# A change to a kernel

A Trainium2 kernel in raw Bass. Each change is traced through the code before it is run; then its result is given, and at the end why.

## The inputs

From the reference program:

~~~python
kernel_name = 'mk_decoder_postln_d1_seqx_r4_c6a8c0'
~~~

The reference program's inputs, by name, type and shape:

~~~text
x: float32 [16, 128, 256]
ctx_1024: float32 [16, 128, 256]
L0_attn_w_q: float32 [256, 1024]
L0_attn_w_k: float32 [256, 1024]
L0_attn_w_v: float32 [256, 1024]
L0_attn_w_o: float32 [1024, 256]
L0_xattn_Wq: float32 [256, 1024]
L0_xattn_Wk: float32 [256, 1024]
L0_xattn_Wv: float32 [256, 1024]
L0_xattn_Wo: float32 [1024, 256]
L0_ffn_router_kernel_DE: float32 [256, 8]
L0_ffn_kernel_gating_EDF: float32 [8, 256, 512]
L0_ffn_kernel_up_EDF: float32 [8, 256, 512]
L0_ffn_kernel_down_EFD: float32 [8, 512, 256]
~~~

## The kernel

This version passes the check below. Parts that the changes do not touch are left out, as marked.

~~~python
from contextlib import ExitStack
import concourse.bass as bass
from concourse import mybir
ALU = mybir.AluOpType
ACT = mybir.ActivationFunctionType
AX = mybir.AxisListType
F32 = mybir.dt.float32
F32R = mybir.dt.float32r
BF16 = mybir.dt.bfloat16
P = 128
HEADS = 16
DH = 64
# ... lines 13 to 18 left out
PAIR = 2
# ... lines 20 to 22 left out
RING = 4
# ... lines 24 to 26 left out
class Count:
    def __init__(self, before, first, per):
        self.before, self.first, self.per = before, first, per
    def at(self, it, n):
        if isinstance(it, int) and it == 0:
            return self.before + n
        return it * self.per + (self.before + self.first - self.per + n)
def schedule(cross, first, last):
    slots = [[("Q", 1), ("K", 1)],
# ... lines 36 to 42 left out
    if not first:
        slots[OUT_SLOT] += [("OUT", 0), ("OUT", 1)] if cross else [("OUT", None)]
    if not last:
        slots[5] += [("XT", 0)] + ([("XT", 1)] if cross else [])
    if last:
        slots[6] = []
    return slots
def banked(cross, slots):
    full = [j for s in schedule(cross, False, False) for j in s]
    return [[(j, full.index(j) % 2) for j in s] for s in slots]
def hi_ops(job):
    return {"K": 2, "OUT": 0}.get(job[0], 1)
def attention_stage(nc, ctx, tag, cross, x_dram, kv_dram, w_sb, mask, ident, ident16, psum, sb_of, y_drams, w_ready,
                    each_pass_sync=None, each_pass_vector=None):
    NIT = x_dram.shape[0] // PAIR
    D = x_dram.shape[2]
    KT = D // P
# ... lines 60 to 64 left out
    def sem(name):
        return ctx.enter_context(nc.semaphore(f"{tag}_{name}"))
    x_in, kv_in, res_in = sem("x_in"), sem("kv_in"), sem("res_in")
    job_mm, job_hi, job_free = sem("job_mm"), sem("job_hi"), sem("job_free")
    scores_ready, max_ready, exp_done = sem("scores_ready"), sem("max_ready"), sem("exp_done")
    recip_ready, probs_ready = sem("recip_ready"), sem("probs_ready")
    tr_done, pt_hi_done, pt_lo_done = sem("tr_done"), sem("pt_hi_done"), sem("pt_lo_done")
    pv_done, o_hi_done, o_lo_done = sem("pv_done"), sem("o_hi_done"), sem("o_lo_done")
    var_ready, stats_ready, moments_ready, rstd_ready, y_ready, y_stored = (
        sem("var_ready"), sem("stats_ready"), sem("moments_ready"), sem("rstd_ready"), sem("y_ready"), sem("y_stored"))
# ... lines 75 to 77 left out
    T = sb_of
    wq_hi, wq_lo, wk_hi, wk_lo, wv_hi, wv_lo, wo_hi, wo_lo = w_sb
    job_bank, S, PT, OT = psum
# ... lines 81 to 87 left out
    raw_in = [x_in, kv_in]
    def passes(emit, epilogue, eng):
        emit(0, True, False)
        with eng.Fori(1, NIT - 1) as it:
# ... lines 92 to 112 left out
        before = {}
# ... lines 114 to 118 left out
    def sync_program(sp):
        def xt_jobs(i, first):
            return C_job.at(i, [n for row in numbered(first, False) for n, j, _ in row if j[0] == "XT"][-1] + 1)
        def load_x(i):
            sp.dma_start(raw[0][:, :, :], x_pairs[i]).then_inc(x_in, 16)
            if cross:
                sp.dma_start(raw[1][:, :, :], kv_pairs[i]).then_inc(kv_in, 16)
        def store_y_load_res(i):
            sp.wait_ge(y_ready, i * PAIR)
            for y in y_pairs:
                sp.dma_start(y[i - 1], T["y_out"][:, :, :]).then_inc(y_stored, 16)
            sp.wait_ge(y_stored, i * STORED)
            sp.dma_start(T["x_res"][:, :, :], x_pairs[i]).then_inc(res_in, 16)
        def also(i):
            if each_pass_sync is not None:
                each_pass_sync(sp, i)
        load_x(0)
        sp.dma_start(T["x_res"][:, :, :], x_pairs[0]).then_inc(res_in, 16)
        sp.wait_ge(job_mm, len(PRE) - 2)
        load_x(1)
        sp.wait_ge(job_mm, xt_jobs(0, True))
# ... lines 140 to 143 left out
        with sp.Fori(2, NIT - 1) as i:
            sp.wait_ge(job_mm, xt_jobs(i - 1, False))
# ... lines 146 to 150 left out
        sp.wait_ge(y_ready, NIT * PAIR)
        for y in y_pairs:
            sp.dma_start(y[NIT - 1], T["y_out"][:, :, :]).then_inc(y_stored, 16)
        sp.wait_ge(y_stored, NIT * STORED)
    def tensor_program(pe):
        weight_of = {("Q", 0): 1, ("K", 0): 2, ("V", 0, 0): 3, [j for j in full if j[0] == "OUT"][0]: 4}
        def job_matmuls(job, bank, it, xt_of):
# ... lines 158 to 161 left out
            if kind == "XT":
                src, n = job[1], xt_of
                pe.wait_ge(raw_in[src], 16 * n + 16)
                for k in range(KT):
                    for b in range(PAIR):
                        mm = pe.transpose(ps[:, (k * PAIR + b) * P:(k * PAIR + b + 1) * P],
                                          raw[src][:, b, k * P:(k + 1) * P], ident[:, :])
                return mm
            if kind in "QK":
# ... lines 171 to 173 left out
                for c in range(CHUNKS):
                    cols = slice((g * CHUNKS + c) * P, (g * CHUNKS + c + 1) * P)
                    n = 0
                    for k in range(KT):
                        for w, t in terms(w_hi, w_lo, t_hi, t_lo):
                            mm = pe.matmul(ps[:, c * PAIR * P:(c + 1) * PAIR * P], w[:, k, cols], t[:, k, :],
                                           start=(n == 0), stop=(n == 3 * KT - 1))
                            n += 1
                return mm
            if kind == "V":
                _, b, half = job
                t_hi, t_lo = xT[1]
                n = 0
                for k in range(KT):
                    for t, w in terms(t_hi, t_lo, wv_hi, wv_lo):
                        mm = pe.matmul(ps[:, :], t[:, k, b * P:(b + 1) * P], w[:, k, half * 512:(half + 1) * 512],
                                       start=(n == 0), stop=(n == 3 * KT - 1))
                        n += 1
                return mm
            bs = range(PAIR) if job[1] is None else [job[1]]
            NC = GROUPS * CHUNKS
            for at, b in enumerate(bs):
                n = 0
                for c in range(NC):
                    for o, w in terms(T["oT_hi"], T["oT_lo"], wo_hi, wo_lo):
                        mm = pe.matmul(ps[:, at * D:(at + 1) * D], o[:, c, b, :], w[:, c, :],
                                       start=(n == 0), stop=(n == 3 * NC - 1))
                        n += 1
            return mm
        def qk(it, k):
# ... lines 204 to 207 left out
            if not (isinstance(it, int) and it == 0 and k < 2):
                pe.wait_ge(exp_done, C_unit.at(it, k - 1))
            for c in range(CHUNKS):
                out = S[k % 2][:, c * 2 * P:(c + 1) * 2 * P]
                n = 0
                for q, kk in terms(T["qT_hi"], T["qT_lo"], T["kT_hi"], T["kT_lo"]):
                    mm = pe.matmul(out, q[:, g % 2, c, b, :],
# ... lines 215 to 217 left out
                if not cross:
                    mm = pe.matmul(out, ident16[:, :], mask[:, :], start=False, stop=True)
            mm.then_inc(scores_ready, 1)
        def K_jobs(it):
            first, last = (isinstance(it, int) and it == 0), (isinstance(it, int) and it == NIT - 1)
            out = {0: C_job.at(it, 0)}
            for row in numbered(first, last):
                for n, j, _ in row:
# ... lines 226 to 228 left out
        def transposes(it, k):
            pe.wait_ge(probs_ready, C_unit.at(it, k + 1))
            if not (isinstance(it, int) and it == 0 and k < 2):
                pe.wait_ge(pt_lo_done, C_unit.at(it, k - 1))
            for h in range(UNIT_HEADS):
                mm = pe.transpose(PT[k % 2][:, h * P:(h + 1) * P], T["probs"][:, k % RING, h, :], ident[:, :])
            mm.then_inc(tr_done, 1)
        def pv(it, k):
            g, b = divmod(k % UNITS, PAIR)
            pe.wait_ge(pt_lo_done, C_unit.at(it, k + 1))
            if not (isinstance(it, int) and it == 0 and k < 2):
                pe.wait_ge(o_lo_done, C_unit.at(it, k - 1))
            if k in (0, 1, UNITS // 2, UNITS // 2 + 1):
                first, last = (isinstance(it, int) and it == 0), (isinstance(it, int) and it == NIT - 1)
                n = [n for row in numbered(first, last) for n, j, _ in row
                     if j == ("V", b, k // (UNITS // 2))][0]
                pe.wait_ge(job_free, C_job.at(it, n + 1))
            for c in range(CHUNKS):
                cols = slice((g * CHUNKS + c) * P, (g * CHUNKS + c + 1) * P)
                n = 0
                for v, p in terms(T["v_hi"], T["v_lo"], T["pT_hi"], T["pT_lo"]):
                    mm = pe.matmul(OT[k % 2][:, c * 2 * P:(c + 1) * 2 * P], v[:, b, cols],
# ... lines 251 to 253 left out
            mm.then_inc(pv_done, 1)
        def run_job(it, n, job, bank, before, pre_xt=None):
# ... lines 256 to 304 left out
    def job_dst(job):
# ... lines 306 to 311 left out
        if kind == "V":
            _, b, half = job
# ... lines 314 to 317 left out
    def scalar_program(act):
# ... lines 319 to 330 left out
        def exp(it, k):
            act.wait_ge(max_ready, C_unit.at(it, k + 1))
            if not (isinstance(it, int) and it == 0 and k < RING):
# ... lines 334 to 339 left out
        def pt_hi(it, k):
            act.wait_ge(tr_done, C_unit.at(it, k + 1))
            if not (isinstance(it, int) and it == 0 and k < 2):
# ... lines 343 to 375 left out
    def vector_program(dve):
# ... lines 377 to 387 left out
        def out_part(job, bank, jobs_done, pair):
            bs = list(range(PAIR)) if job[1] is None else [job[1]]
            dve.wait_ge(job_mm, jobs_done)
            dve.wait_ge(res_in, 16 * pair + 16)
            dve.tensor_tensor(T["y_sum"][:, bs[0]:bs[-1] + 1, :],
                              job_bank[bank][:, 0:len(bs) * D].rearrange("p (b d) -> p b d", d=D),
                              T["x_res"][:, bs[0]:bs[-1] + 1, :], ALU.add).then_inc(job_free, 1)
# ... lines 395 to 405 left out
        def neg_max(it, k):
            dve.wait_ge(scores_ready, C_unit.at(it, k + 1))
            dve.tensor_reduce(T["neg_max"][:, k % RING, :], S[k % 2][:, :].rearrange("p (h t) -> p h t", t=P),
                              AX.X, ALU.max, negate=True).then_inc(max_ready, 1)
        def recip(it, k):
            dve.wait_ge(exp_done, C_unit.at(it, k + 1))
            if not (isinstance(it, int) and it == 0 and k < RING):
# ... lines 413 to 462 left out
        def ln_count(it):
            first, last = False, (isinstance(it, int) and it == NIT - 1)
            n = [n for row in numbered(first, last) for n, j, _ in row if j[0] == "OUT"][-1]
# ... lines 466 to 484 left out
    def gpsimd_program(pool):
# ... lines 486 to 490 left out
        def rstd(pair):
            pool.wait_ge(moments_ready, pair * PAIR + PAIR)
            pool.tensor_tensor(T["var_eps"][:, :], T["mv"][:, :, 1], T["eps"][:, :], ALU.add).then_inc(var_ready, 1)
# ... lines 494 to 513 left out
def build(nc, args, out):
    (x, ctxt, a_wq, a_wk, a_wv, a_wo, c_wq, c_wk, c_wv, c_wo, router, w_gate, w_up, w_down) = args
    B, S, D = x.shape
    KT = D // P
    E = HEADS * DH
    NX, _, F = w_gate.shape
    FT = F // P
# ... lines 521 to 526 stand in the diff
    assert B // PAIR == NX and P == S
    x1 = nc.dram_tensor("x1_scratch", (B, S, D), F32).ap()
    x2 = nc.dram_tensor("x2_scratch", (TOK + P, D), F32).ap()
    acc = nc.dram_tensor("acc_scratch", (TOK + P, D), F32).ap()
    slots = nc.dram_tensor("slots_scratch", (TILES * P, META), F32).ap()
    with ExitStack() as ctx:
        def sb(name, shape, dt=F32, stack=ctx):
            return stack.enter_context(nc.sbuf_tensor(name, shape, dt))
        def sem(name):
            return ctx.enter_context(nc.semaphore(name))
        T = {}
        for n in ("x_raw", "c_raw", "x_res", "y_sum", "y_out"):
            T[n] = sb(n, [P, PAIR, D])
        T["neg_max"] = sb("neg_max", [P, RING, UNIT_HEADS])
        T["row_sum"] = sb("row_sum", [P, RING, UNIT_HEADS])
        T["row_inv"] = sb("row_inv", [P, RING, UNIT_HEADS])
        T["bn"] = sb("bn", [P, PAIR, 6])
        T["mv"] = sb("mv", [P, PAIR, 2])
        for n in ("rstd", "var_eps", "minus_half", "eps"):
            T[n] = sb(n, [P, PAIR])
        ident = sb("ident", [P, P])
        ident16 = sb("ident16", [P, P], BF16)
        mask = sb("mask", [P, 2 * P], BF16)
        absmax = sb("absmax", [P, NX, 2])
        def table(name, *shape, dt=F32, stack=ctx):
            return sb(name, [P, *shape], dt, stack)
        wr = table("router_w", KT, NX)
        e_of = table("e_of", NX)
        tie = table("tie", NX)
        below = table("below", NX, NX)
        edges = table("edges", NT)
        tile_no = table("tile_no", TILES)
        earlier = table("earlier", P, dt=BF16)
        ones16 = table("ones16", P, dt=BF16)
# ... lines 561 to 567 stand in the diff
        cmp8 = table("cmp8", NX, NX)
        slot_f = [table(f"slot_f{i}", NT) for i in range(2)]
# ... lines 570 to 576 stand in the diff
            "wmax", "wall", "w_exp", "w_inv", "w_scale", "act_inv"))
        fbn, fmv = table("fbn", 4, 6), table("fmv", 4, 2)
        fvar, frstd, f_half = table("fvar", 4), table("frstd", 4), table("f_half", 4)
        att = ExitStack()
        for n in ("xT", "cT"):
            for part in ("hi", "lo"):
                T[f"{n}_{part}"] = sb(f"{n}_{part}", [P, KT, PAIR * P], F32R, att)
        for part in ("hi", "lo"):
            T[f"qT_{part}"] = sb(f"qT_{part}", [P, 2, CHUNKS, PAIR, P], F32R, att)
            T[f"kT_{part}"] = sb(f"kT_{part}", [P, 2, CHUNKS, PAIR, 2, P], F32R, att)
            T[f"v_{part}"] = sb(f"v_{part}", [P, PAIR, E], F32R, att)
            T[f"pT_{part}"] = sb(f"pT_{part}", [P, 2, UNIT_HEADS, P], F32R, att)
            T[f"oT_{part}"] = sb(f"oT_{part}", [P, E // P, PAIR, P], F32R, att)
        T["probs"] = sb("probs", [P, RING, UNIT_HEADS, P], F32, att)
        raw_w = [sb(f"raw_{n}", [P, KT * E], F32, att) for n in WEIGHT_NAMES]
        w_sb = []
        for n, (a, b) in zip(WEIGHT_NAMES, [(KT, E)] * 3 + [(E // P, D)]):
            w_sb += [sb(f"{n}_hi", [P, a, b], F32R, att), sb(f"{n}_lo", [P, a, b], F32R, att)]
        scan_w = sb("scan_w", [P, 2, KT, F], F32, att)
        att.close()
# ... lines 597 to 604 stand in the diff
        lg, pr, sub, one1, one2, tmp8, tmp8b = (table(n, NT, NX, stack=late) for n in (
            "lg", "pr", "sub", "one1", "one2", "tmp8", "tmp8b"))
        both16 = table("both16", NT, NX, dt=BF16, stack=late)
        pad = [table(f"pad{i}", NT // 2 + NT, NX, stack=late) for i in range(2)]
# ... lines 609 to 622 stand in the diff
        w_in = [[sem(f"{tag}_{n}_in") for n in WEIGHT_NAMES] for tag in ("self", "cross")]
        w_hi_done, w_ready = sem("w_hi_done"), sem("w_ready")
        consts, zeroed, k_zeroed = sem("consts"), sem("zeroed"), sem("k_zeroed")
# ... lines 626 to 632 stand in the diff
        chain, exp1_in, exp1, exp2_in, exp2 = sem("chain"), sem("exp1_in"), sem("exp1"), sem("exp2_in"), sem("exp2")
        picked, ranks, slots_ready, plan_ready = sem("picked"), sem("ranks"), sem("slots_ready"), sem("plan_ready")
# ... lines 635 to 641 stand in the diff
        f_in, f_stats, f_mom, f_var, f_rstd, f_done, f_out = (
            sem("f_in"), sem("f_stats"), sem("f_mom"), sem("f_var"), sem("f_rstd"), sem("f_done"), sem("f_out"))
        def scan_load(sp, i):
            if not (isinstance(i, int) and i == 0):
                sp.wait_ge(scan_done, i)
            for n, w in enumerate((w_gate, w_up)):
                sp.dma_start(scan_w[:, n, :, :], w[i].rearrange("(k p) f -> p k f", p=P)).then_inc(scan_in, 16)
        def scan_max(dve, i):
            dve.wait_ge(scan_in, 32 * i + 32)
            dve.wait_ge(k_zeroed, 2)
            dve.tensor_reduce(absmax[:, i, :] if isinstance(i, int) else
                              absmax[:, bass.ds(i, 1), :].rearrange("p a b -> p (a b)"),
                              scan_w[:, :, :, :].rearrange("p n k f -> p n (k f)"), AX.X, ALU.max,
                              apply_absolute_value=True).then_inc(scan_done, 1)
        self_att = attention_stage(nc, ctx, "self", False, x, x, w_sb, mask, ident, ident16, psum, T, [x1],
                                   (w_ready, 0), scan_load, scan_max)
        cross_att = attention_stage(nc, ctx, "cross", True, x1, ctxt, w_sb, mask, ident, ident16, psum, T,
                                    [t[0:TOK, :].rearrange("(b p) d -> b p d", p=S) for t in (x2, acc)],
                                    (w_ready, 4))
        pe_end_self, pe_end_cross = self_att[5]["pe"], cross_att[5]["pe"]
        def load_weights(eng, ws, w_in):
            for n, w in enumerate(ws):
                k = KT if n < 3 else E // P
                eng.dma_start(raw_w[n][:, :].rearrange("p (k n) -> p k n", k=k),
# ... lines 666 to 673 left out
        def split_lo(dve, stage, n):
            dve.wait_ge(w_hi_done, stage * 4 + n + 1)
            dve.scalar_tensor_tensor(flat(w_sb[2 * n + 1]), raw_w[n][:, :], DH ** -0.5 if n == 0 else 1.0,
                                     flat(w_sb[2 * n]).bitcast(F32), ALU.mult, ALU.subtract).then_inc(w_ready, 1)
        def experts2(t, e):
            return t[:, e, :, :].rearrange("p k n -> p (k n)")
# ... lines 680 to 687 stand in the diff
            load_weights(sp, (a_wq, a_wk, a_wv, a_wo), w_in[0])
            sp.dma_start(wr[:, :, :], router.rearrange("(k p) e -> p k e", p=P)).then_inc(wr_in, 16)
            self_att[0](sp)
            cross_att[0](sp)
            sp.wait_ge(*pe_end_cross)
            sp.dma_start(rows2[:, :, :], x2[0:TOK, :].rearrange("(t p) d -> p t d", p=P)).then_inc(rows_in, 16)
            for e in range(NX):
                if e >= 2:
                    sp.wait_ge(raw_lo, 3 * (e - 1))
# ... lines 697 to 704 stand in the diff
            NC = NT // 4
            for c in range(NC + 1):
                if c < NC:
                    if c >= 2:
                        sp.wait_ge(f_done, 4 * (c - 1))
                    sp.dma_start(fin_in[c % 2][:, :, :], fin_src[c]).then_inc(f_in, 16)
                    sp.wait_ge(f_in, 16 * (c + 1))
                if c >= 1:
                    sp.wait_ge(f_done, 4 * c)
                    if c >= 2:
                        sp.wait_ge(f_out, 16 * (c - 1))
                    sp.dma_start(fin_dst[c - 1], fin_out[(c - 1) % 2][:, :, :]).then_inc(f_out, 16)
            sp.wait_ge(f_out, 16 * NC)
        @block.gpsimd
        def _(pool):
            pool.memset(ident[:, :], 0.0).then_inc(zeroed, 1)
# ... lines 721 to 723 left out
            for m in (ident, ident16):
# ... lines 725 to 748 left out
            for t, pattern, base, per_partition in (
                    (e_of[:, :], [[1, NX]], 0, 0), (tie[:, :], [[-1, NX]], NX, 0),
                    (edges[:, :], [[P, NT]], 0, 0), (tile_no[:, :], [[1, TILES]], 0, 0),
                    (unused[:, :, 1].bitcast(I32), [[0, TILES]], TOK, 1),
                    (meta[0][:, :, 1].bitcast(I32), [[P, NT]], 0, 1),
                    (meta[1][:, :, 1].bitcast(I32), [[P, NT]], 0, 1)):
                pool.iota(t, pattern, base=base, channel_multiplier=per_partition,
                          allow_small_or_imprecise_dtypes=True).then_inc(tables_pool, 1)
                n += 1
                pool.wait_ge(tables_pool, n)
            for t, v in ((below[:, :, :], 1.0), (earlier[:, :], 1.0), (ones16[:, :], 1.0), (zero_row[:, :], 0.0), (unused[:, :, 0], 0.0),
                         (f_half[:, :], -0.5)):
# ... lines 761 to 766 stand in the diff
                               pattern=[[1, P]], channel_multiplier=-1).then_inc(tables_pool, 1)
            n += 2
            pool.wait_ge(tables_pool, n)
            pool.dma_start(slots.rearrange("(j p) c -> p j c", p=P), unused[:, :, :]).then_inc(unused_out, 16)
            pool.dma_start(x2[TOK:TOK + P, :], zero_row[:, :]).then_inc(unused_out, 16)
            pool.dma_start(acc[TOK:TOK + P, :], zero_row[:, :]).then_inc(unused_out, 16)
# ... lines 773 to 775 left out
            pool.partition_all_reduce(wall[:, :], wmax[:, :], P, bass.bass_isa.ReduceOp.max).then_inc(max_all, 1)
            cross_att[4](pool)
            pool.wait_ge(unused_out, 48)
            for which in range(2):
                pool.wait_ge(slots_ready, which + 1)
                for t in range(NT):
                    pool.indirect_dma_start(out=slots, out_offset=bass.IndirectOffsetOnAxis(
# ... lines 783 to 804 stand in the diff
                pool.wait_ge(y_sb, j + 1)
# ... lines 806 to 823 stand in the diff
        @block.scalar
        def _(act):
            split_hi(act, 0)
            self_att[2](act)
            act.wait_ge(*pe_end_self)
            split_hi(act, 1)
            cross_att[2](act)
            act.wait_ge(*pe_end_cross)
            for c in range(NCH):
                for k in range(KT):
                    act.wait_ge(x2T_mm, c * KT + k + 1)
                    if c >= 2 and k == 0:
                        act.wait_ge(log_mm, c - 1)
                    act.activation(x2T[c % 2][:, k, :], psum[0][k][:, :], ACT.Copy).then_inc(x2T_sb, 1)
            act.wait_ge(exp1_in, 1)
            act.activation(pr[:, :, :], sub[:, :, :], ACT.Exp).then_inc(exp1, 1)
# ... lines 840 to 886 stand in the diff
                dve.memset(T[f"kT_{part}"][:, :, :, :, :, :].rearrange("p a c b h t -> p (a c b h t)").bitcast(F32),
                           0.0).then_inc(k_zeroed, 1)
            dve.wait_ge(k_zeroed, 2)
            for n in range(4):
                split_lo(dve, 0, n)
            self_att[3](dve)
# ... lines 893 to 895 left out
            def link(ins):
                done[0] += 1
                ins.then_inc(chain, 1)
                dve.wait_ge(chain, done[0])
            dve.wait_ge(scan_done, NX)
            dve.tensor_reduce(wmax[:, :], absmax[:, :, :].rearrange("p e n -> p n e"), AX.X, ALU.max)\
# ... lines 902 to 904 left out
            link(dve.tensor_single_scalar(w_inv[:, :].bitcast(I32), w_exp[:, :].bitcast(I32), 0x7F800000,
# ... lines 906 to 922 left out
            link(dve.tensor_reduce(col[:, :], lg[:, :, :], AX.X, ALU.max))
            TTs(sub[:, :, :], lg[:, :, :], over(col[:, :]), ALU.subtract).then_inc(exp1_in, 1)
            dve.wait_ge(exp1, 1)
            link(dve.tensor_reduce(col[:, :], pr[:, :, :], AX.X, ALU.add))
            link(dve.reciprocal(col2[:, :], col[:, :]))
            link(TTs(lg[:, :, :], pr[:, :, :], over(col2[:, :]), ALU.mult))
            def pick(probs, top, one):
                link(dve.tensor_reduce(top, probs, AX.X, ALU.max))
                link(TTs(tmp8[:, :, :], probs, over(top), ALU.is_equal))
                link(TTs(tmp8b[:, :, :], tmp8[:, :, :], under(tie[:, :], NT), ALU.mult))
                link(dve.tensor_reduce(col2[:, :], tmp8b[:, :, :], AX.X, ALU.max))
                link(TTs(one, tmp8b[:, :, :], over(col2[:, :]), ALU.is_equal))
            pick(lg[:, :, :], p1[:, :], one1[:, :, :])
            link(dve.scalar_tensor_tensor(sub[:, :, :], one1[:, :, :], -2.0, lg[:, :, :], ALU.mult, ALU.add))
            pick(sub[:, :, :], p2[:, :], one2[:, :, :])
            TTs(both16[:, :, :], one1[:, :, :], one2[:, :, :], ALU.add).then_inc(picked, 1)
            TTs(col[:, :], p2[:, :], p1[:, :], ALU.subtract).then_inc(exp2_in, 1)
            dve.wait_ge(exp2, 1)
            link(dve.tensor_scalar(col2[:, :], wt2[:, :], 1.0, None, ALU.add))
# ... lines 942 to 953 left out
            step = 1
            while step < NT:
                link(TTs(pad[1 - src][:, H:H + NT, :], pad[src][:, H:H + NT, :], pad[src][:, H - step:H + NT - step, :],
                         ALU.add))
                src, step = 1 - src, 2 * step
            total = pad[src][:, H + NT - 1, :]
            link(dve.tensor_copy(ntok[:, :], total))
# ... lines 961 to 967 stand in the diff
            link(TTs(tmp8[:, :, :], tmp8b[:, :, :], under(end_e[:, :], NT), ALU.add))
            for which, one in enumerate((one1, one2)):
                link(TTs(tmp8b[:, :, :], tmp8[:, :, :], one[:, :, :], ALU.mult))
                link(dve.tensor_reduce(slot_f[which][:, :], tmp8b[:, :, :], AX.X, ALU.add))
                dve.tensor_copy(slot_i[which][:, :], slot_f[which][:, :]).then_inc(slots_ready, 1)
            link(TTs(cum1[:, :], cum0[:, :], tiles_e[:, :], ALU.add))
            link(TTs(mine[:, :, :], over(tile_no[:, :]), under(cum0[:, :], TILES), ALU.is_ge))
            link(TTs(mine2[:, :, :], over(tile_no[:, :]), under(cum1[:, :], TILES), ALU.is_ge))
            link(TTs(mine[:, :, :], mine[:, :, :], mine2[:, :, :], ALU.subtract))
            link(TTs(mine2[:, :, :], mine[:, :, :], under(e_of[:, :], TILES), ALU.mult))
            link(dve.tensor_reduce(expert_f[:, :], mine2[:, :, :], AX.X, ALU.add))
            dve.tensor_copy(expert_i[:, :], expert_f[:, :]).then_inc(plan_ready, 1)
            def expert_lo(e):
                for n, w in enumerate((wg, wu)):
                    dve.wait_ge(raw_hi, 3 * e + n + 1)
                    dve.scalar_tensor_tensor(experts2(w[1], e), raw_x[e % 2][n][:, :], w_scale[:, n:n + 1],
                                             experts2(w[0], e), ALU.mult, ALU.subtract).then_inc(raw_lo, 1)
# ... lines 985 to 994 stand in the diff
                                         ALU.mult, ALU.subtract).then_inc(xt_lo, 1)
            def hidden(j, s):
                dve.wait_ge(u_mm, j + 1)
                dve.wait_ge(silu_done, j + 1)
                dve.scalar_tensor_tensor(hid[s][:, :], u_ps[s][:, :], act_inv[:, 1:2], gated[:, :],
                                         ALU.mult, ALU.mult).then_inc(hid_done, 1)
            def turn_h(j):
# ... lines 1002 to 1045 stand in the diff
                for t in range(4):
                    dve.bn_stats(fbn[:, t, :], src[:, t, :]).then_inc(f_stats, 1)
                dve.wait_ge(f_stats, 4 * (c + 1))
                for t in range(4):
                    dve.bn_aggr(fmv[:, t, :], fbn[:, t, :]).then_inc(f_mom, 1)
                dve.wait_ge(f_mom, 4 * (c + 1))
                dve.tensor_scalar(fvar[:, :], fmv[:, :, 1], EPS, None, ALU.add).then_inc(f_var, 1)
# ... lines 1053 to 1055 left out
                for t in range(4):
                    dve.tensor_scalar(fin_out[c % 2][:, t, :], src[:, t, :], fmv[:, t, 0:1], frstd[:, t:t + 1],
                                      ALU.subtract, ALU.mult).then_inc(f_done, 1)
        @block.tensor
        def _(pe):
            def router_chunk(c):
                pe.wait_ge(x2T_sb, (c + 1) * KT)
                if c:
                    pe.wait_ge(log_sb, c)
                for k in range(KT):
                    mm = pe.matmul(psum[3][0][0:NX, :], wr[:, k, :], x2T[c % 2][:, k, :], start=(k == 0),
                                   stop=(k == KT - 1))
                mm.then_inc(log_mm, 1)
# ... lines 1069 to 1074 left out
            for c in range(NCH):
                for k in range(KT):
                    if c:
                        pe.wait_ge(x2T_sb, (c - 1) * KT + k + 1)
                    for t in range(CT):
                        mm = pe.transpose(psum[0][k][:, t * P:(t + 1) * P], rows2[:, c * CT + t, k * P:(k + 1) * P],
                                          ident[:, :])
                    mm.then_inc(x2T_mm, 1)
                if c:
                    router_chunk(c - 1)
            router_chunk(NCH - 1)
            pe.wait_ge(log_sb, NCH)
            for t in range(NT):
                mm = pe.transpose(psum[3][1][:, t * NX:(t + 1) * NX], logT[:, t * P:(t + 1) * P], ident[0:NX, 0:NX])
            mm.then_inc(logits_mm, 1)
            pe.wait_ge(picked, 1)
# ... lines 1091 to 1110 stand in the diff
                    for k in range(KT):
                        for xx, ww in terms(xt16[s][0], xt16[s][1], w[0], w[1]):
                            mm = pe.matmul(ps[:, :], xx[:, k, :], ww[:, bass.ds(e, 1), k, :].rearrange("p a f -> p (a f)"),
# ... lines 1114 to 1129 stand in the diff
                    for hh, ww in terms(hidT[0], hidT[1], wd[0], wd[1]):
                        mm = pe.matmul(y_ps[:, 0:D], hh[:, k, :], ww[:, bass.ds(e, 1), k, :].rearrange("p a d -> p (a d)"),
# ... lines 1132 to 1159 stand in the diff
_OUTS = [((16, 128, 256), "float32")]
def kernel(**inputs):
    import numpy as _np
    import concourse.bacc as _bacc
    from concourse import mybir as _mybir
    from concourse.bass_utils import run_bass_kernel_spmd as _run
    nc = _bacc.Bacc("TRN2", target_bir_lowering=False, num_devices=1)
# ... lines 1167 to 1179 left out
~~~

## The check

Each version is built for the chip and then run in the instruction-level simulator with its race detector on. The run must end, and the outputs must be finite and agree with the reference within bounds. A version can fail by a data race, a semaphore race, a deadlock, NaN or inf, wrong values, a read of memory that it has not written, or a refusal by the build. The simulator fills memory that was never written with NaN and refuses most reads of bytes that still belong to an earlier tile. The race detector takes semaphore waits and drains, with what follows from them, as order. Queue order serves between TensorE's matmuls and transposes, except in the row-tile case below; on another engine it does not order a compute instruction's write after an earlier compute instruction's read, whatever the distance. It also counts as data races, when nothing orders them, two engines on one PSUM bank and 32-partition quadrant, reads included; two matmuls from different row tiles of one tiling mode into one bank and quadrant; and two Pool instructions in which different Q7 cores both read or both write the same 16 partitions, the cores being counted from each operand's start partition. A wait on an engine's compute instruction covers its earlier compute instructions. Most reads of SBUF or PSUM bytes last written under another tensor's name are refused, padding included.

## Change 1, to the kernel above

~~~diff
--- before.py
+++ after.py
@@ -521,6 +521,7 @@
     TOK = B * S
     NT = TOK // P
     TILES = (2 * TOK) // P + NX - 1
+    AHEAD = 4
     META = 2
     H16 = mybir.dt.float16
     I32 = mybir.dt.int32
@@ -561,7 +562,7 @@
         zero_row = table("zero_row", D)
         unused = table("unused_slots", TILES, META)
         meta = [table(f"meta{i}", NT, META) for i in range(2)]
-        slot = table("slot_meta", TILES, META)
+        slot = table("slot_meta", TILES + 1, META)
         col, col2, p1, p2, wt1, wt2 = (table(n, NT) for n in ("col", "col2", "p1", "p2", "wt1", "wt2"))
         ntok, tiles_e, cum0, cum1, end_e = (table(n, NX) for n in ("ntok", "tiles_e", "cum0", "cum1", "end_e"))
         cmp16 = table("cmp16", NX, NT)
@@ -570,7 +571,7 @@
         slot_i = [table(f"slot_i{i}", NT, dt=I32) for i in range(2)]
         expert_f = table("expert_f", TILES)
         expert_i = table("expert_i", TILES, dt=I32)
-        get_tok = [table(f"get_tok{i}", 1, dt=I32) for i in range(2)]
+        get_tok = [table(f"get_tok{i}", 1, dt=I32) for i in range(AHEAD)]
         put_tok = [table(f"put_tok{i}", 1, dt=I32) for i in range(2)]
         row_w = [table(f"row_w{i}", 1) for i in range(2)]
         wmax, wall, w_exp, w_inv, w_scale, act_inv = (table(n, 2) for n in (
@@ -597,8 +598,8 @@
         wg = [sb(f"wg_{part}", [P, NX, KT, F], H16) for part in ("hi", "lo")]
         wu = [sb(f"wu_{part}", [P, NX, KT, F], H16) for part in ("hi", "lo")]
         wd = [sb(f"wd_{part}", [P, NX, FT, D], F32R) for part in ("hi", "lo")]
+        raw_x = [[sb(f"raw_expert{i}_{n}", [P, KT * F]) for n in ("gate", "up", "down")] for i in range(2)]
         late = ExitStack()
-        raw_x = [[sb(f"raw_expert{i}_{n}", [P, KT * F], F32, late) for n in ("gate", "up", "down")] for i in range(2)]
         rows2 = sb("rows2", [P, NT, D], F32, late)
         x2T = [sb(f"x2T{i}", [P, KT, 512], F32, late) for i in range(2)]
         logT = sb("logits_T", [NX, TOK], F32, late)
@@ -609,14 +610,13 @@
         mine, mine2 = (t[:, :, :].rearrange("p k t -> p (k t)")[:, 0:TILES * NX].rearrange("p (j e) -> p j e", e=NX)
                        for t in x2T)
         late.close()
-        xrow = [sb(f"xrow{i}", [P, D]) for i in range(2)]
+        xrow = [sb(f"xrow{i}", [P, D]) for i in range(AHEAD)]
         xt16 = [[sb(f"xt16_{part}{i}", [P, KT, P], H16) for part in ("hi", "lo")] for i in range(2)]
         gated = sb("gated", [P, F])
         hid = [sb(f"hidden{i}", [P, F]) for i in range(2)]
         hidT = [sb(f"hiddenT_{part}", [P, FT, P], F32R) for part in ("hi", "lo")]
         yrow = [sb(f"yrow{i}", [P, D]) for i in range(2)]
-        fin_in = [sb(f"fin_in{i}", [P, 4, D]) for i in range(2)]
-        fin_out = [sb(f"fin_out{i}", [P, 4, D]) for i in range(2)]
+        fin_in, fin_out = ([raw_x[i][n][:, :].rearrange("p (t d) -> p t d", d=D) for i in range(2)] for n in range(2))
         psum = [[ctx.enter_context(nc.psum_tensor(f"{n}{i}", [P, 512], F32)) for i in range(2)]
                 for n in ("job", "scores", "probsT", "outT")]
         xt_ps, g_ps, u_ps, (ht_ps, y_ps) = psum
@@ -626,7 +626,7 @@
         tables, tables_pool = sem("tables"), sem("tables_pool")
         scan_in, scan_done, max_all, scale_ready = sem("scan_in"), sem("scan_done"), sem("max_all"), sem("scale_ready")
         wr_in, rows_in = sem("wr_in"), sem("rows_in")
-        raw_in = sem("raw_in")
+        raw_in = [sem("raw_in_even"), sem("raw_in_odd")]
         raw_hi, raw_lo = sem("raw_hi"), sem("raw_lo")
         x2T_mm, x2T_sb, log_mm, log_sb, logits_mm = (
             sem("x2T_mm"), sem("x2T_sb"), sem("log_mm"), sem("log_sb"), sem("logits_mm"))
@@ -635,7 +635,7 @@
         unused_out, dispatched, slots_in = sem("unused_out"), sem("dispatched"), sem("slots_in")
         get_ready, put_ready, w_kept, pool_step = sem("get_ready"), sem("put_ready"), sem("w_kept"), sem("pool_step")
         xt_mm, xt_hi, xt_lo = sem("xt_mm"), sem("xt_hi"), sem("xt_lo")
-        x_gathered = [sem("x_gathered_even"), sem("x_gathered_odd")]
+        x_gathered = [sem(f"x_gathered{i}") for i in range(AHEAD)]
         g_mm, u_mm, silu_done, hid_done, ht_mm, ht_hi, ht_lo = (
             sem("g_mm"), sem("u_mm"), sem("silu_done"), sem("hid_done"), sem("ht_mm"), sem("ht_hi"), sem("ht_lo"))
         y_mm, y_sb, y_added = sem("y_mm"), sem("y_sb"), sem("y_added")
@@ -680,8 +680,24 @@
         TOK_CHUNK = 512
         NCH = TOK // TOK_CHUNK
         CT = TOK_CHUNK // P
-        LOOP = (TILES - 3) // 2
-        assert TILES % 2 == 1
+        SPLIT_FIRST = 3
+        LOOP = TILES // AHEAD
+        def expert_steps(eng, step):
+            for j in range(AHEAD):
+                step(j, j)
+            with eng.Fori(1, LOOP) as m:
+                for c in range(AHEAD):
+                    step(m * AHEAD + c, c)
+            for j in range(LOOP * AHEAD, TILES):
+                step(j, j % AHEAD)
+        def within(j):
+            return not isinstance(j, int) or j < TILES
+        def splits_at(j):
+            if not isinstance(j, int) or j >= AHEAD:
+                return []
+            e = SPLIT_FIRST + j
+            return list(range(e, NX)) if j == AHEAD - 1 else [e]
+        assert LOOP * AHEAD + 1 < TILES
         block = ctx.enter_context(nc.Block())
         @block.sync
         def _(sp):
@@ -697,8 +713,7 @@
                 for n, w in enumerate((w_gate, w_up, w_down)):
                     k = KT if n < 2 else FT
                     sp.dma_start(raw_x[e % 2][n][:, :].rearrange("p (k f) -> p k f", k=k),
-                                 w[e].rearrange("(k p) f -> p k f", p=P)).then_inc(raw_in, 16)
-                sp.wait_ge(raw_in, 48 * (e + 1))
+                                 w[e].rearrange("(k p) f -> p k f", p=P)).then_inc(raw_in[e % 2], 16)
             sp.wait_ge(y_added, 16 * TILES)
             fin_src = acc[0:TOK, :].rearrange("(c t p) d -> c p t d", p=P, t=4)
             fin_dst = out.rearrange("b p d -> (b p) d").rearrange("(c t p) d -> c p t d", p=P, t=4)
@@ -761,6 +776,8 @@
                 pool.memset(t, v).then_inc(tables_pool, 1)
                 n += 1
                 pool.wait_ge(tables_pool, n)
+            pool.tensor_copy(slot[:, TILES:TILES + 1, :], unused[:, 0:1, :]).then_inc(tables_pool, 1)
+            n += 1
             pool.affine_select(out=below[:, :, :], in_=below[:, :, :], compare_op=ALU.is_gt, fill=0.0, base=0,
                                pattern=[[1, NX], [-1, NX]], channel_multiplier=0).then_inc(tables_pool, 1)
             pool.affine_select(out=earlier[:, :], in_=earlier[:, :], compare_op=ALU.is_gt, fill=0.0, base=0,
@@ -783,22 +800,21 @@
                         ap=slot_i[which][:, t:t + 1], axis=0), in_=meta[which][:, t, :], in_offset=None)\
                         .then_inc(dispatched, 16)
             pool.wait_ge(dispatched, 32 * NT)
-            pool.dma_start(slot[:, :, :], slots.rearrange("(j p) c -> p j c", p=P)).then_inc(slots_in, 16)
+            pool.dma_start(slot[:, 0:TILES, :], slots.rearrange("(j p) c -> p j c", p=P)).then_inc(slots_in, 16)
             pool.wait_ge(slots_in, 16)
-            pool.wait_ge(raw_lo, 3 * NX)
             def step():
                 pool.sem_inc(pool_step, 1)
-            def gather(j, s, first):
-                if not first:
-                    pool.wait_ge(xt_mm, j - 1)
-                pool.tensor_copy(get_tok[s][:, :], slot[:, bass.ds(j, 1), 1].bitcast(I32)).then_inc(get_ready, 1)
+            def gather(j, c):
+                if not isinstance(j, int) or j >= AHEAD:
+                    pool.wait_ge(xt_mm, j - AHEAD + 1)
+                pool.tensor_copy(get_tok[c][:, :], slot[:, bass.ds(j, 1), 1].bitcast(I32)).then_inc(get_ready, 1)
                 pool.wait_ge(get_ready, j + 1)
                 step()
-                pool.indirect_dma_start(out=xrow[s][:, :], out_offset=None, in_=x2,
-                                        in_offset=bass.IndirectOffsetOnAxis(ap=get_tok[s][:, :], axis=0))\
-                    .then_inc(x_gathered[s], 16)
-            def add_rows(j, s, first):
-                if not first:
+                pool.indirect_dma_start(out=xrow[c][:, :], out_offset=None, in_=x2,
+                                        in_offset=bass.IndirectOffsetOnAxis(ap=get_tok[c][:, :], axis=0))\
+                    .then_inc(x_gathered[c], 16)
+            def add_rows(j, s):
+                if not isinstance(j, int) or j >= 1:
                     pool.wait_ge(y_added, 16 * j)
                 pool.tensor_copy(put_tok[s][:, :], slot[:, bass.ds(j, 1), 1].bitcast(I32)).then_inc(put_ready, 1)
                 pool.wait_ge(put_ready, j + 1)
@@ -806,18 +822,13 @@
                 step()
                 pool.indirect_dma_start(out=acc, out_offset=bass.IndirectOffsetOnAxis(ap=put_tok[s][:, :], axis=0),
                                         in_=yrow[s][:, :], in_offset=None, compute_op=ALU.add).then_inc(y_added, 16)
-            gather(0, 0, True)
-            gather(1, 1, True)
-            gather(2, 0, False)
-            add_rows(0, 0, True)
-            with pool.Fori(0, LOOP) as m:
-                j = m * 2 + 1
-                gather(j + 2, 1, False)
-                add_rows(j, 1, False)
-                gather(j + 3, 0, False)
-                add_rows(j + 1, 0, False)
-            add_rows(TILES - 2, 1, False)
-            add_rows(TILES - 1, 0, False)
+            for c in range(AHEAD):
+                gather(c, c)
+            def expert_step(j, c):
+                if within(j + AHEAD if isinstance(j, int) else j):
+                    gather(j + AHEAD, c)
+                add_rows(j, c % 2)
+            expert_steps(pool, expert_step)
             for c in range(NT // 4):
                 pool.wait_ge(f_var, c + 1)
                 pool.tensor_tensor(frstd[:, :], fvar[:, :], f_half[:, :], ALU.pow).then_inc(f_rstd, 1)
@@ -840,47 +851,43 @@
             act.wait_ge(exp2_in, 1)
             act.activation(wt2[:, :], col[:, :], ACT.Exp).then_inc(exp2, 1)
             act.wait_ge(scale_ready, 1)
-            for e in range(NX):
-                act.wait_ge(raw_in, 48 * (e + 1))
+            def expert_hi(e):
+                act.wait_ge(raw_in[e % 2], 48 * (e // 2 + 1))
                 for n, w in enumerate((wg, wu)):
                     act.activation(experts2(w[0], e), raw_x[e % 2][n][:, :], ACT.Copy,
                                    scale=w_scale[:, n:n + 1]).then_inc(raw_hi, 1)
                 act.activation(experts2(wd[0], e), raw_x[e % 2][2][:, :], ACT.Copy).then_inc(raw_hi, 1)
-            act.wait_ge(raw_lo, 3 * NX)
-            def turn_x(j, s, first):
+            def turn_x(j, s):
                 act.wait_ge(xt_mm, j + 1)
-                if not first:
+                if not isinstance(j, int) or j >= 2:
                     act.wait_ge(u_mm, j - 1)
                 act.activation(xt16[s][0][:, :, :].rearrange("p k t -> p (k t)"), xt_ps[s][:, 0:KT * P], ACT.Copy,
                                scale=X_SCALE).then_inc(xt_hi, 1)
-            def silu(j, s, first):
+            def silu(j, s):
                 act.wait_ge(g_mm, j + 1)
-                if not first:
+                if not isinstance(j, int) or j >= 1:
                     act.wait_ge(hid_done, j)
                 act.activation(gated[:, :], g_ps[s][:, :], ACT.Silu, scale=act_inv[:, 0:1]).then_inc(silu_done, 1)
-            def turn_h(j, first):
+            def turn_h(j):
                 act.wait_ge(ht_mm, j + 1)
-                if not first:
+                if not isinstance(j, int) or j >= 1:
                     act.wait_ge(y_mm, j)
                 act.activation(hidT[0][:, :, :].rearrange("p k t -> p (k t)"), ht_ps[:, :], ACT.Copy)\
                     .then_inc(ht_hi, 1)
-            turn_x(0, 0, True)
-            turn_x(1, 1, True)
-            silu(0, 0, True)
-            turn_h(0, True)
-            silu(1, 1, False)
-            turn_x(2, 0, False)
-            with act.Fori(0, LOOP) as m:
-                j = m * 2 + 1
-                turn_h(j, False)
-                silu(j + 1, 0, False)
-                turn_x(j + 2, 1, False)
-                turn_h(j + 1, False)
-                silu(j + 2, 1, False)
-                turn_x(j + 3, 0, False)
-            turn_h(TILES - 2, False)
-            silu(TILES - 1, 0, False)
-            turn_h(TILES - 1, False)
+            for e in range(SPLIT_FIRST):
+                expert_hi(e)
+            turn_x(0, 0)
+            turn_x(1, 1)
+            silu(0, 0)
+            def expert_step(j, c):
+                for e in splits_at(j):
+                    expert_hi(e)
+                turn_h(j)
+                if within(j + 1):
+                    silu(j + 1, (c + 1) % 2)
+                if within(j + 2):
+                    turn_x(j + 2, c % 2)
+            expert_steps(act, expert_step)
         @block.vector
         def _(dve):
             for part in ("hi", "lo"):
@@ -961,7 +968,8 @@
             link(TTs(tmp8[:, :, :], pad[src][:, H:H + NT, :], tot_ps, ALU.subtract))
             link(TTs(tmp8b[:, :, :], tmp8[:, :, :], before_ps, ALU.add))
             link(TTs(cmp16[:, :, :], over(ntok[:, :], NT), under(edges[:, :], NX), ALU.is_gt))
-            link(dve.tensor_reduce(tiles_e[:, :], cmp16[:, :, :], AX.X, ALU.add))
+            link(dve.tensor_reduce(cum1[:, :], cmp16[:, :, :], AX.X, ALU.add))
+            link(dve.tensor_scalar(tiles_e[:, :], cum1[:, :], 1.0, None, ALU.max))
             link(TTs(cmp8[:, :, :], below[:, :, :], under(tiles_e[:, :], NX), ALU.mult))
             link(dve.tensor_reduce(cum0[:, :], cmp8[:, :, :], AX.X, ALU.add))
             link(dve.tensor_scalar(end_e[:, :], cum0[:, :], float(P), None, ALU.mult))
@@ -985,10 +993,7 @@
                 dve.wait_ge(raw_hi, 3 * e + 3)
                 TTs(experts2(wd[1], e), raw_x[e % 2][2][:, :], experts2(wd[0], e).bitcast(F32),
                     ALU.subtract).then_inc(raw_lo, 1)
-            for e in range(NX):
-                expert_lo(e)
-            dve.wait_ge(slots_in, 16)
-            def turn_x(j, s, first):
+            def turn_x(j, s):
                 dve.wait_ge(xt_hi, j + 1)
                 dve.scalar_tensor_tensor(xt16[s][1][:, :, :].rearrange("p k t -> p (k t)"), xt_ps[s][:, 0:KT * P],
                                          X_SCALE, xt16[s][0][:, :, :].rearrange("p k t -> p (k t)"),
@@ -1002,44 +1007,29 @@
                 dve.wait_ge(ht_hi, j + 1)
                 TTs(hidT[1][:, :, :].rearrange("p k t -> p (k t)"), ht_ps[:, :],
                     hidT[0][:, :, :].rearrange("p k t -> p (k t)").bitcast(F32), ALU.subtract).then_inc(ht_lo, 1)
-            def weigh(j, s, first):
-                dve.wait_ge(slots_in, 16)
+            def weigh(j, s):
                 dve.tensor_copy(row_w[s][:, :], slot[:, bass.ds(j, 1), 0]).then_inc(w_kept, 1)
-                if not first:
+                if not isinstance(j, int) or j >= 2:
                     dve.wait_ge(y_added, 16 * (j - 1))
                 dve.wait_ge(y_mm, j + 1)
                 dve.wait_ge(w_kept, j + 1)
                 dve.tensor_scalar(yrow[s][:, :], y_ps[:, 0:D], row_w[s][:, :], None, ALU.mult).then_inc(y_sb, 1)
-            turn_x(0, 0, True)
-            turn_x(1, 1, True)
+            for e in range(SPLIT_FIRST):
+                expert_lo(e)
+            dve.wait_ge(slots_in, 16)
+            turn_x(0, 0)
+            turn_x(1, 1)
             hidden(0, 0)
-            turn_h(0)
-            hidden(1, 1)
-            turn_x(2, 0, False)
-            weigh(0, 0, True)
-            turn_h(1)
-            hidden(2, 0)
-            turn_x(3, 1, False)
-            weigh(1, 1, True)
-            turn_h(2)
-            hidden(3, 1)
-            turn_x(4, 0, False)
-            weigh(2, 0, False)
-            with dve.Fori(1, LOOP) as m:
-                j = m * 2 + 1
+            def expert_step(j, c):
+                for e in splits_at(j):
+                    expert_lo(e)
                 turn_h(j)
-                hidden(j + 1, 0)
-                turn_x(j + 2, 1, False)
-                weigh(j, 1, False)
-                turn_h(j + 1)
-                hidden(j + 2, 1)
-                turn_x(j + 3, 0, False)
-                weigh(j + 1, 0, False)
-            turn_h(TILES - 2)
-            hidden(TILES - 1, 0)
-            weigh(TILES - 2, 1, False)
-            turn_h(TILES - 1)
-            weigh(TILES - 1, 0, False)
+                if within(j + 1):
+                    hidden(j + 1, (c + 1) % 2)
+                if within(j + 2):
+                    turn_x(j + 2, c % 2)
+                weigh(j, c % 2)
+            expert_steps(dve, expert_step)
             for c in range(NT // 4):
                 src = fin_in[c % 2]
                 dve.wait_ge(f_in, 16 * (c + 1))
@@ -1091,20 +1081,17 @@
             m = both16[:, :, :].rearrange("p t e -> p (t e)")
             pe.matmul(psum[2][0][:, 0:NT * NX], earlier[:, :], m, start=True, stop=True)
             pe.matmul(psum[2][1][:, 0:NT * NX], ones16[:, :], m, start=True, stop=True).then_inc(ranks, 1)
-            pe.wait_ge(raw_lo, 3 * NX)
             pe.wait_ge(plan_ready, 1)
-            def turn_x(j, s, first):
-                if isinstance(j, int):
-                    pe.wait_ge(x_gathered[s], 16 * ((j - s) // 2 + 1))
-                else:
-                    pe.wait_ge(x_gathered[s], (j - s) * 8 + 16)
-                if not first:
+            def turn_x(j, c):
+                pe.wait_ge(x_gathered[c], (j - c) * (16 // AHEAD) + 16)
+                if not isinstance(j, int) or j >= 2:
                     pe.wait_ge(xt_lo, j - 1)
                 for k in range(KT):
-                    mm = pe.transpose(xt_ps[s][:, k * P:(k + 1) * P], xrow[s][:, k * P:(k + 1) * P], ident[:, :])
+                    mm = pe.transpose(xt_ps[c % 2][:, k * P:(k + 1) * P], xrow[c][:, k * P:(k + 1) * P], ident[:, :])
                 mm.then_inc(xt_mm, 1)
             def gate_up(j, s):
                 e = pe.value_load(expert_i[0:1, bass.ds(j, 1)], min_val=0, max_val=NX - 1)
+                pe.wait_ge(raw_lo, e * 3 + 3)
                 pe.wait_ge(xt_lo, j + 1)
                 for ps, w, done in ((g_ps[s], wg, g_mm), (u_ps[s], wu, u_mm)):
                     n = 0
@@ -1114,16 +1101,15 @@
                                            start=(n == 0), stop=(n == 3 * KT - 1))
                             n += 1
                     mm.then_inc(done, 1)
-                return e
             def turn_h(j, s):
                 pe.wait_ge(hid_done, j + 1)
                 for k in range(FT):
                     mm = pe.transpose(ht_ps[:, k * P:(k + 1) * P], hid[s][:, k * P:(k + 1) * P], ident[:, :])
                 mm.then_inc(ht_mm, 1)
-            def down(j, first):
+            def down(j):
                 e = pe.value_load(expert_i[0:1, bass.ds(j, 1)], min_val=0, max_val=NX - 1)
                 pe.wait_ge(ht_lo, j + 1)
-                if not first:
+                if not isinstance(j, int) or j >= 1:
                     pe.wait_ge(y_sb, j)
                 n = 0
                 for k in range(FT):
@@ -1132,28 +1118,17 @@
                                        start=(n == 0), stop=(n == 3 * FT - 1))
                         n += 1
                 mm.then_inc(y_mm, 1)
-            turn_x(0, 0, True)
-            turn_x(1, 1, True)
+            turn_x(0, 0)
+            turn_x(1, 1)
             gate_up(0, 0)
-            turn_h(0, 0)
-            gate_up(1, 1)
-            turn_x(2, 0, False)
-            down(0, True)
-            with pe.Fori(0, LOOP) as m:
-                j = m * 2 + 1
-                turn_h(j, 1)
-                gate_up(j + 1, 0)
-                turn_x(j + 2, 1, False)
-                down(j, False)
-                turn_h(j + 1, 0)
-                gate_up(j + 2, 1)
-                turn_x(j + 3, 0, False)
-                down(j + 1, False)
-            turn_h(TILES - 2, 1)
-            gate_up(TILES - 1, 0)
-            down(TILES - 2, False)
-            turn_h(TILES - 1, 0)
-            down(TILES - 1, False)
+            def expert_step(j, c):
+                turn_h(j, c % 2)
+                if within(j + 1):
+                    gate_up(j + 1, (c + 1) % 2)
+                if within(j + 2):
+                    turn_x(j + 2, (c + 2) % AHEAD)
+                down(j)
+            expert_steps(pe, expert_step)
 _INS = ["x", "ctx_1024", "L0_attn_w_q", "L0_attn_w_k", "L0_attn_w_v", "L0_attn_w_o", "L0_xattn_Wq", "L0_xattn_Wk",
         "L0_xattn_Wv", "L0_xattn_Wo", "L0_ffn_router_kernel_DE", "L0_ffn_kernel_gating_EDF", "L0_ffn_kernel_up_EDF",
         "L0_ffn_kernel_down_EFD"]
~~~

### Trace

1. Inventory, in the diff's order.
 - AHEAD = 4.
 - `slot` grows to TILES + 1 columns, `get_tok` to four.
 - `raw_x` moves out of `late`; `xrow` becomes four; `fin_in`/`fin_out` become views of `raw_x[i][0]` and `raw_x[i][1]`.
 - `raw_in` splits into two semaphores, `x_gathered` into four.
 - `expert_steps`, `within` and `splits_at` appear; LOOP = TILES // AHEAD.
 - SP drops its per-expert `raw_in` wait.
 - Pool copies `unused` into the extra `slot` column, drops `wait_ge(raw_lo, 3 * NX)`, and gathers four ahead.
 - ACT and DVE split three experts first, the rest inside steps.
 - `tiles_e` gets a floor of 1 through `cum1`.
 - PE waits `raw_lo` at `e * 3 + 3` per tile.

2. Sizes. B = 16, S = 128, D = 256: TOK = 2048, NT = 16, NX = 8, TILES = 39, LOOP = 9. The steps run j = 0..3, then m = 1..8 (j = 4..35; the kernel's other Fori loops have an exclusive end), then 36, 37, 38. Each j appears once. The assert 37 < 39 holds. `ps[:, :]` of 512 columns as matmul output gives F = 512, so `raw_x` rows hold 1024 elements, and `(t d)` with d = 256 gives t = 4, as `fin_src` needs.

3. Space. `raw_x` was the first tensor of `late`, directly after `wd`; now it sits at the same place, so the `late` peak is the old one. In bytes: wg, wu, wd 131072; raw_x 24576; rows2 16384; x2T 8192; logT 8192; lg and the rest 3584 + 256 + 1536. That is 193792. The base tensors are near 17040, in all about 210830 against the about 208 KiB usable that the Trainium skill's SBUF page gives. The growth is 8 bytes in `slot` and two 4-byte `get_tok`, at most some 96 with 32-byte padding. The tensors after `late` total 18 KiB against 37.25 KiB, so they add no peak.

4. What do they now overlay? xrow 4 KiB, xt16 2, gated 2, hid 4, hidT 4 fill exactly the 16 KiB of `rows2`; yrow takes the first 2 KiB of `x2T[0]`, which also holds `mine`. Are the old readers finished? `rows2` is read by PE transposes; Pool's first gather follows `slots_in`, `dispatched`, `slots_ready`, and that DVE work follows the logits made from these transposes. `mine` is last read by the linked TTs that makes `mine2`, and DVE waits on `chain` before going on. All later tenants are fully written under their own name before being read. Pool's dropped `raw_lo` wait guarded an overlap with `raw_x` that no longer exists.

5. Gathers. gather(j) for j ≥ 4 waits `xt_mm` ≥ j - 3, so transposes 0..j-4 are finished and `xrow[c]` is free; PE had waited the earlier gather, so `get_tok[c]` is free too. PE waits `(j - c) * 4 + 16`: tile 0 gives 16, tile 4 gives 32, tile 38 with c = 2 gives 160, its tenth gather. Only one gather per semaphore can be in flight. In the loop j = 35 issues gather(39): does it read unwritten `slot`? Column 39 comes from `pool.tensor_copy(slot[:, TILES:TILES + 1, :], unused[:, 0:1, :])`, whose source was waited through `tables_pool`. The token is TOK + p, a row zeroed and waited by `unused_out` 48. Nothing consumes it, and nothing else writes xrow[3] after. j = 36 would gather 40, but `within(40)` is false.

6. `tables_pool` counts. The copy adds one, `n += 1`, and `n += 2` still covers the two selects, so Pool's wait is for everything. Other engines' waits on it, if any, stand in left-out lines and cannot be judged.

7. Expert loads. SP loads e ≥ 2 after `raw_lo` ≥ 3(e - 1), so the expert two back was read by ACT and DVE (`expert_lo` waits `raw_hi`). ACT waits `raw_in[e % 2]` ≥ 48(e // 2 + 1): e = 0: 48, e = 2: 96, e = 7: 192. Can load e + 2 fill the count for e? It starts only after `raw_lo` of e, itself after that ACT wait. No.

8. Deadlock over late experts? `tiles_e` ≥ 1 makes tile j's expert at most j (past the end, `expert_f` is 0). DVE does 0, 1, 2 first, then 3 in step 0, 4 in step 1, 5 in step 2, 6 and 7 in step 3, each before `hidden(j + 1)`, which needs expert j + 1 at most. At step 3 ACT's expert_hi(7) needs load 7, needing `raw_lo` 18: expert 5, from the head of DVE step 2, which needs only ACT's own step 2. Closed. Tile count with the floor: k nonempty experts give at most 32 + k - 1, plus 8 - k, which is 39. It fits.

9. Weights on PE. `pe.wait_ge(raw_lo, e * 3 + 3)` covers gate, up and down, hi included through `raw_hi`; down(j) follows gate_up(j) on PE with the same e. ACT and DVE meanwhile write other experts' slices. A register wait value is already used in `j + 1`. `raw_lo` rises on DVE alone, so the same increments meet it.

10. Compute steps, middle trip j = 5. PE: turn_h(5) waits `hid_done` 6; gate_up(6) overwrites g_ps[0]/u_ps[0], read by silu(4)/hidden(4), both within hid_done 6. turn_x(7) waits `xt_lo` 6, freeing xt_ps[1]. down(5) waits `ht_lo` 6 and `y_sb` 5. ACT turn_x(7) waits `u_mm` 6, so xt16[1] is free; silu(6) waits hid_done 6; turn_h(5) waits y_mm 5. DVE hidden(6) overwrites hid[0], read by PE turn_h(4), covered by ht_hi 6. weigh(5) rewrites row_w[1] after weigh(4) waited `y_mm` 5, and down(4) had waited y_sb 4, covering weigh(3). yrow[1] waits y_added 64, adds 0..3. Pool: gather(9) waits xt_mm 6, add_rows(5) waits y_added 80 and y_sb 6. No engine waits on a later one in a ring: gather(7), wanted by PE, was issued at Pool step 3.

11. Tail: j = 36 does gate_up 37 and turn_x 38; 37 does gate_up 38; 38 only turn_h, down, weigh. ACT and DVE match. Counts end at 39, and SP waits 16 * 39.

12. Final views. SP writes `fin_in` after `y_added`, which follows y_sb, hence all expert_lo reads and, through raw_hi, ACT's. DVE writes `fin_out` after `f_in`, issued after the same wait, so its own old reads of `raw_x[i][1]` are ordered too. The store-side wait for reuse stands in left-out lines 1053-1055.

13. `cum1` as scratch: each step is linked, and it is rewritten later by `cum0 + tiles_e`. The single `slots_in` wait on DVE precedes every weigh.

14. Weighing: no fault found in the printed lines. The riskiest new access is PE's read of `wg[:, e]` while later experts are still being split; `pe.wait_ge(raw_lo, e * 3 + 3)` closes it, with the `ALU.max` floor keeping it free of deadlock. The residual doubt is unseen `tables_pool` waiters and the unconsumed gather 39. The forecast is a pass.

Verdict before the run: it passes the check (chance of passing: 82 in 100).

### Result

The version passed the check.

## Why change 1 passed

A near version failed with a data race:

~~~text
RaceCondition: Single-core race (core 0)
WRITE(get_tok0) without proper synchronization with prior op READ(get_tok0) that updates x_gathered0 to 16, but this WRITE only waited on x_gathered0 >= 0.
Prior Instruction I-727 :  PL DMACopy out=[dt.float32@xrow0_set:[[256, 128], [1, 256]]] in=[dt.float32@x2_scratch_set:[[256, 2176], [1, 256]], dt.int32@get_tok0_set:[[1, 128], [1, 1]], R[Pool_last_index_725]] queue=qPoolDynamic mode=Copy oob_is_err=True cce_op=AluOpType.bypass single_packet=False ant_dge_precooked=False  update:S[x_gathered0]+=16
[cut]
~~~

From that version to this one:

~~~diff
--- before.py
+++ after.py
@@ -806,7 +806,7 @@
                 pool.sem_inc(pool_step, 1)
             def gather(j, c):
-                pool.tensor_copy(get_tok[c][:, :], slot[:, bass.ds(j, 1), 1].bitcast(I32)).then_inc(get_ready, 1)
                 if not isinstance(j, int) or j >= AHEAD:
                     pool.wait_ge(xt_mm, j - AHEAD + 1)
+                pool.tensor_copy(get_tok[c][:, :], slot[:, bass.ds(j, 1), 1].bitcast(I32)).then_inc(get_ready, 1)
                 pool.wait_ge(get_ready, j + 1)
                 step()
~~~

The likeliest break is the reuse of `get_tok[c]`. A gather's DMA reads its indices from `get_tok[c]` after Pool has issued it, so Pool's queue order does not protect them from a later `tensor_copy`.

`pool.wait_ge(xt_mm, j - AHEAD + 1)` stands before that copy. For gather(4) it waits `xt_mm` ≥ 1. PE raises `xt_mm` for tile 0 only after `pe.wait_ge(x_gathered[c], (j - c) * (16 // AHEAD) + 16)`, which is 16 for j = 0. Gather(0) has therefore finished before `get_tok[0]` and `xrow[0]` are rewritten. The kernel before the change did the same with two buffers and `pool.wait_ge(xt_mm, j - 1)`.

The near version put the copy above the wait. Its message names a WRITE of `get_tok0` against the READ by DMA I-727, which raises `x_gathered0` to 16, while the write had "only waited on x_gathered0 >= 0". The write is not printed; it is likely gather(4)'s copy in Pool's step 0.

The deciding rule comes from the Trainium skill's DMA page and the message: a DMA's full completion count shows that it is done; its issue does not. The chain through PE carries that count to Pool. The near version was not run on a chip, where the early copy could change indices still being read.

The trace in hindsight. The forecast was right. Step 5 decided it: `xt_mm` ≥ j - 3 frees `xrow[c]`, and "PE had waited the earlier gather, so `get_tok[c]` is free too". That is the order whose loss the near version shows.

Recounted: 39 tiles, 193792 bytes, waits of 16, 32 and 160, and the j = 5 trip all hold.

Step 6 left open whether other engines wait on `tables_pool`, and step 12 the store-side wait, which stands in left-out lines. Step 3's base of about 17040 bytes needs `UNIT_HEADS`, which is not printed. The pass settles these for this check, and also the unconsumed gather(39). It settles nothing about the chip.

To carry over. When a prefetch of indirect DMAs is deepened, check that the wait showing the earlier DMA complete stands before the rewrite of its index tile, and not only before the next DMA is issued.
